# Tensor engine filler matmuls in the opening phase: helper moved and its trip condition narrowed

A Trainium2 kernel in raw Bass, reviewed for correctness before it was run.

## The reference

~~~python
import numpy as np
import jax
import jax.numpy as jnp
def _softmax(x, axis=-1):
    return jax.nn.softmax(x, axis=axis)
def _gelu(x):
    return jax.nn.gelu(x, approximate=True)
def _silu(x):
    return jax.nn.silu(x)
def _sigmoid(x):
    return jax.nn.sigmoid(x)
def _layernorm(x, axis=-1, eps=1e-05):
    m = jnp.mean(x, axis=axis, keepdims=True)
    v = jnp.var(x, axis=axis, keepdims=True)
    return (x - m) / jnp.sqrt(v + eps)
def _scatter_add(tgt, idx, src, axis=0):
    return tgt.at[idx].add(src)
def _segment_sum(src, seg, n):
    return jax.ops.segment_sum(src, seg, n)
kernel_name = 'mk_adaln_d1_jaxref_r8_9a4510'
def setup_inputs(seed: int=0):
    np.random.seed(seed)
    _w = jnp.asarray
    def _L0_attn_setup():
        import jax, jax.numpy as jnp
        import numpy as np
        D_MODEL = 128
        D_HEAD = 64
        EPS = 1e-06
        def _forward(x, norm_w, Wq, Wk, Wv, wi_w, wi_b, wf_w, wf_b, Wo, bo, Wout):
            B, T, d_model = x.shape
            d = Wq.shape[0]
            scale = 1.0 / jnp.sqrt(jnp.asarray(d, x.dtype))
            normed = x * jax.lax.rsqrt(jnp.mean(x * x, axis=-1, keepdims=True) + EPS) * norm_w
            q = jnp.einsum('btm,dm->btd', normed, Wq) * scale
            k = jnp.einsum('btm,dm->btd', normed, Wk) * scale
            v = jnp.einsum('btm,dm->btd', normed, Wv)
            zi = jnp.einsum('btm,m->bt', normed, wi_w[0]) + wi_b[0]
            zf = jnp.einsum('btm,m->bt', normed, wf_w[0]) + wf_b[0]
            o = jax.nn.sigmoid(jnp.einsum('btm,dm->btd', normed, Wo) + bo)
            qT = jnp.moveaxis(q, 1, 0)
            kT = jnp.moveaxis(k, 1, 0)
            vT = jnp.moveaxis(v, 1, 0)
            ziT = jnp.moveaxis(zi, 1, 0)
            zfT = jnp.moveaxis(zf, 1, 0)
            oT = jnp.moveaxis(o, 1, 0)
            C0 = jnp.zeros((B, d, d), x.dtype)
            n0 = jnp.zeros((B, d), x.dtype)
            m0 = jnp.full((B,), -jnp.inf, x.dtype)
            def step(carry, inp):
                C, n, m = carry
                q_t, k_t, v_t, zi_t, zf_t, o_t = inp
                m_t = jnp.maximum(zf_t + m, zi_t)
                i_p = jnp.exp(zi_t - m_t)
                f_p = jnp.exp(zf_t + m - m_t)
                C_t = f_p[:, None, None] * C + i_p[:, None, None] * (v_t[:, :, None] * k_t[:, None, :])
                n_t = f_p[:, None] * n + i_p[:, None] * k_t
                Cq = jnp.einsum('bij,bj->bi', C_t, q_t)
                denom = jnp.maximum(jnp.abs(jnp.sum(n_t * q_t, axis=-1, keepdims=True)), 1.0)
                h = o_t * Cq / denom
                return ((C_t, n_t, m_t), h)
            (C_f, n_f, m_f), hT = jax.lax.scan(step, (C0, n0, m0), (qT, kT, vT, ziT, zfT, oT))
            h = jnp.moveaxis(hT, 0, 1)
            out = x + jnp.einsum('btd,md->btm', h, Wout)
            return out
        key = jax.random.key(seed)
        ks = jax.random.split(key, 12)
        s = 0.02
        B, T = (8, 256)
        return {'x': jax.random.normal(ks[0], (B, T, D_MODEL), dtype=jnp.float32), 'norm_w': jnp.ones((D_MODEL,), dtype=jnp.float32), 'Wq': jax.random.normal(ks[1], (D_HEAD, D_MODEL), dtype=jnp.float32) * s, 'Wk': jax.random.normal(ks[2], (D_HEAD, D_MODEL), dtype=jnp.float32) * s, 'Wv': jax.random.normal(ks[3], (D_HEAD, D_MODEL), dtype=jnp.float32) * s, 'wi_w': jax.random.normal(ks[4], (1, D_MODEL), dtype=jnp.float32) * s, 'wi_b': jnp.zeros((1,), dtype=jnp.float32), 'wf_w': jax.random.normal(ks[5], (1, D_MODEL), dtype=jnp.float32) * s, 'wf_b': jnp.zeros((1,), dtype=jnp.float32), 'Wo': jax.random.normal(ks[6], (D_HEAD, D_MODEL), dtype=jnp.float32) * s, 'bo': jnp.zeros((D_HEAD,), dtype=jnp.float32), 'Wout': jax.random.normal(ks[7], (D_MODEL, D_HEAD), dtype=jnp.float32) * s}
    _L0_attn_in = _L0_attn_setup()
    def _L0_ffn_setup():
        import jax, jax.numpy as jnp
        import numpy as np
        HIDDEN = 128
        NUM_EXPERTS = 8
        TOP_K = 2
        B, S = (4, 128)
        key = jax.random.key(seed)
        ks = jax.random.split(key, 8)
        H, E = (HIDDEN, NUM_EXPERTS)
        sc = lambda fan_in: 1.0 / np.sqrt(fan_in)
        x = jax.random.normal(ks[0], (B, S, H), dtype=jnp.float32)
        Wr = jax.random.uniform(ks[1], (H, E), minval=-sc(H), maxval=sc(H), dtype=jnp.float32)
        br = jax.random.uniform(ks[2], (E,), minval=-sc(H), maxval=sc(H), dtype=jnp.float32)
        W1 = jax.random.uniform(ks[3], (E, H, 2 * H), minval=-sc(H), maxval=sc(H), dtype=jnp.float32)
        b1 = jax.random.uniform(ks[4], (E, 2 * H), minval=-sc(H), maxval=sc(H), dtype=jnp.float32)
        W2 = jax.random.uniform(ks[5], (E, 2 * H, H), minval=-sc(2 * H), maxval=sc(2 * H), dtype=jnp.float32)
        b2 = jax.random.uniform(ks[6], (E, H), minval=-sc(2 * H), maxval=sc(2 * H), dtype=jnp.float32)
        return {'x': x, 'Wr': Wr, 'br': br, 'W1': W1, 'b1': b1, 'W2': W2, 'b2': b2}
    _L0_ffn_in = _L0_ffn_setup()
    _L0_c = _w((lambda *s: np.random.randn(*s).astype(np.float32) * 0.05)(8, 128))
    _L0_wmod = _w((lambda *s: np.random.randn(*s).astype(np.float32) * 0.05)(128, 6 * 128) * 128 ** (-0.5))
    _d = {'L0_attn_x': _L0_attn_in['x'], 'L0_attn_norm_w': _L0_attn_in['norm_w'], 'L0_attn_Wq': _L0_attn_in['Wq'], 'L0_attn_Wk': _L0_attn_in['Wk'], 'L0_attn_Wv': _L0_attn_in['Wv'], 'L0_attn_wi_w': _L0_attn_in['wi_w'], 'L0_attn_wi_b': _L0_attn_in['wi_b'], 'L0_attn_wf_w': _L0_attn_in['wf_w'], 'L0_attn_wf_b': _L0_attn_in['wf_b'], 'L0_attn_Wo': _L0_attn_in['Wo'], 'L0_attn_bo': _L0_attn_in['bo'], 'L0_attn_Wout': _L0_attn_in['Wout'], 'L0_ffn_Wr': _L0_ffn_in['Wr'], 'L0_ffn_br': _L0_ffn_in['br'], 'L0_ffn_W1': _L0_ffn_in['W1'], 'L0_ffn_b1': _L0_ffn_in['b1'], 'L0_ffn_W2': _L0_ffn_in['W2'], 'L0_ffn_b2': _L0_ffn_in['b2'], 'L0_c': _L0_c, 'L0_wmod': _L0_wmod}
    _x0 = _d['L0_attn_x']
    _d['L0_attn_x'] = jax.random.normal(jax.random.fold_in(jax.random.key(seed), 1), (8, 512, 128), dtype=_x0.dtype)
    del _x0
    return _d
def reference(L0_attn_x, L0_attn_norm_w, L0_attn_Wq, L0_attn_Wk, L0_attn_Wv, L0_attn_wi_w, L0_attn_wi_b, L0_attn_wf_w, L0_attn_wf_b, L0_attn_Wo, L0_attn_bo, L0_attn_Wout, L0_ffn_Wr, L0_ffn_br, L0_ffn_W1, L0_ffn_b1, L0_ffn_W2, L0_ffn_b2, L0_c, L0_wmod):
    def _L0_attn_ref(x, norm_w, Wq, Wk, Wv, wi_w, wi_b, wf_w, wf_b, Wo, bo, Wout):
        import jax, jax.numpy as jnp
        import numpy as np
        D_MODEL = 128
        D_HEAD = 64
        EPS = 1e-06
        def _forward(x, norm_w, Wq, Wk, Wv, wi_w, wi_b, wf_w, wf_b, Wo, bo, Wout):
            B, T, d_model = x.shape
            d = Wq.shape[0]
            scale = 1.0 / jnp.sqrt(jnp.asarray(d, x.dtype))
            normed = x * jax.lax.rsqrt(jnp.mean(x * x, axis=-1, keepdims=True) + EPS) * norm_w
            q = jnp.einsum('btm,dm->btd', normed, Wq) * scale
            k = jnp.einsum('btm,dm->btd', normed, Wk) * scale
            v = jnp.einsum('btm,dm->btd', normed, Wv)
            zi = jnp.einsum('btm,m->bt', normed, wi_w[0]) + wi_b[0]
            zf = jnp.einsum('btm,m->bt', normed, wf_w[0]) + wf_b[0]
            o = jax.nn.sigmoid(jnp.einsum('btm,dm->btd', normed, Wo) + bo)
            qT = jnp.moveaxis(q, 1, 0)
            kT = jnp.moveaxis(k, 1, 0)
            vT = jnp.moveaxis(v, 1, 0)
            ziT = jnp.moveaxis(zi, 1, 0)
            zfT = jnp.moveaxis(zf, 1, 0)
            oT = jnp.moveaxis(o, 1, 0)
            C0 = jnp.zeros((B, d, d), x.dtype)
            n0 = jnp.zeros((B, d), x.dtype)
            m0 = jnp.full((B,), -jnp.inf, x.dtype)
            def step(carry, inp):
                C, n, m = carry
                q_t, k_t, v_t, zi_t, zf_t, o_t = inp
                m_t = jnp.maximum(zf_t + m, zi_t)
                i_p = jnp.exp(zi_t - m_t)
                f_p = jnp.exp(zf_t + m - m_t)
                C_t = f_p[:, None, None] * C + i_p[:, None, None] * (v_t[:, :, None] * k_t[:, None, :])
                n_t = f_p[:, None] * n + i_p[:, None] * k_t
                Cq = jnp.einsum('bij,bj->bi', C_t, q_t)
                denom = jnp.maximum(jnp.abs(jnp.sum(n_t * q_t, axis=-1, keepdims=True)), 1.0)
                h = o_t * Cq / denom
                return ((C_t, n_t, m_t), h)
            (C_f, n_f, m_f), hT = jax.lax.scan(step, (C0, n0, m0), (qT, kT, vT, ziT, zfT, oT))
            h = jnp.moveaxis(hT, 0, 1)
            out = x + jnp.einsum('btd,md->btm', h, Wout)
            return out
        return _forward(x, norm_w, Wq, Wk, Wv, wi_w, wi_b, wf_w, wf_b, Wo, bo, Wout)
    def _L0_ffn_ref(x, Wr, br, W1, b1, W2, b2):
        import jax, jax.numpy as jnp
        import numpy as np
        HIDDEN = 128
        NUM_EXPERTS = 8
        TOP_K = 2
        B, S = (4, 128)
        B_, S_, H = x.shape
        xf = x.reshape(-1, H)
        logits = xf @ Wr + br
        topk_w, topk_idx = jax.lax.top_k(logits, TOP_K)
        topk_w = jax.nn.softmax(topk_w, axis=-1)
        gate = jnp.sum(jax.nn.one_hot(topk_idx, NUM_EXPERTS, dtype=xf.dtype) * topk_w[..., None], axis=1)
        h = jax.nn.relu(jnp.einsum('th,ehf->etf', xf, W1) + b1[:, None, :])
        y = jnp.einsum('etf,efh->eth', h, W2) + b2[:, None, :]
        out = jnp.einsum('te,eth->th', gate, y)
        return out.reshape(B_, S_, H)
    x = L0_attn_x
    mod = (_silu(L0_c) @ L0_wmod).reshape(L0_c.shape[0], 6, 1, -1)
    sa, ca, ga, sb, cb, gb = (mod[:, 0], mod[:, 1], mod[:, 2], mod[:, 3], mod[:, 4], mod[:, 5])
    ga = (2 * (ga >= 0) - 1) * jnp.maximum(jnp.abs(ga), 0.25)
    gb = (2 * (gb >= 0) - 1) * jnp.maximum(jnp.abs(gb), 0.25)
    h = _layernorm(x, axis=-1) * (1 + ca) + sa
    x = x + ga * _L0_attn_ref(h, L0_attn_norm_w, L0_attn_Wq, L0_attn_Wk, L0_attn_Wv, L0_attn_wi_w, L0_attn_wi_b, L0_attn_wf_w, L0_attn_wf_b, L0_attn_Wo, L0_attn_bo, L0_attn_Wout)
    h = _layernorm(x, axis=-1) * (1 + cb) + sb
    x = x + gb * _L0_ffn_ref(h, L0_ffn_Wr, L0_ffn_br, L0_ffn_W1, L0_ffn_b1, L0_ffn_W2, L0_ffn_b2)
    return x
_drawn_inputs = setup_inputs
def setup_inputs(seed=0):
    import zlib
    import numpy as np
    out = dict(_drawn_inputs(seed))
    spreads = {'L0_attn_norm_w': (1.0, 0.6), 'L0_attn_bo': (0.0, 0.8)}
    factors = {'L0_attn_Wq': 8.0,
     'L0_attn_Wk': 8.0,
     'L0_attn_Wv': 8.0,
     'L0_attn_wi_w': 8.0,
     'L0_attn_wf_w': 8.0,
     'L0_attn_Wo': 8.0,
     'L0_attn_Wout': 8.0,
     'L0_ffn_br': 5.638,
     'L0_ffn_b1': 8.0,
     'L0_ffn_b2': 8.0}
    for name, (base, spread) in spreads.items():
        noise = np.random.default_rng([zlib.crc32(name.encode()), seed]).standard_normal(out[name].shape)
        drawn = base * np.exp(spread * noise) if base else spread * noise
        out[name] = jnp.asarray(drawn.astype(out[name].dtype))
    for name, factor in factors.items():
        out[name] = (out[name] * factor).astype(out[name].dtype)
    return out
~~~

## The kernel before

This version passed the check below.

Parts that the change does not touch are left out, as marked.

~~~python
import concourse.bass as bass
from concourse import mybir
from contextlib import ExitStack
def adaln_mlstm_moe_kernel(
    nc: bass.Bass,
    x_in: bass.AP,
    norm_w: bass.AP,
    Wq: bass.AP,
    Wk: bass.AP,
    Wv: bass.AP,
    wi_w: bass.AP,
    wi_b: bass.AP,
    wf_w: bass.AP,
    wf_b: bass.AP,
    Wo: bass.AP,
    bo: bass.AP,
    Wout: bass.AP,
    Wr: bass.AP,
    br: bass.AP,
    W1: bass.AP,
    b1: bass.AP,
    W2: bass.AP,
# ... lines 23 to 26 left out
):
# ... lines 28 to 30 left out
    ALU = mybir.AluOpType
    ACT = mybir.ActivationFunctionType
    P = 128
    B, T, D = x_in.shape
    DH = Wq.shape[0]
    E = Wr.shape[1]
    FF = W1.shape[2]
    NT = T // P
    NU = FF // P
    N = E * NU
    LAG = 3
    NMOD = wmod.shape[1] // D
    LN_EPS, RMS_EPS = 1e-5, 1e-6
    SCALE = float(DH) ** -0.5
    FAR = 1e30
    NZ = DH + 2
    NVO = NZ + DH
    NS = DH + 1
    LO = 32
    GK = LO + E
    R_C, R_B1, R_WI, R_WF, R_NORM, R_END = 0, B, B + E * NU, B + E * NU + 1, B + E * NU + 2, B + E * NU + 3
    WIDTH = [T - P * j for j in range(NT)]
    START = [sum(WIDTH[:j]) for j in range(NT)]
    NW = sum(WIDTH)
    CONSTS = 8 + E
    POOL_STEPS = (1, 8, 9, 10, 11, 12, 13, 14, 15)
    LAST_STEPS = (1, 4, 6, 8, 10, 12)
    ctx = ExitStack()
    with ctx:
        def sb(name, shape, dt=fp32):
            return ctx.enter_context(nc.sbuf_tensor(name, shape, dt))
        def sem(name):
            return ctx.enter_context(nc.semaphore(name))
        ident = sb("ident", [P, P])
        ones = sb("ones", [P, P])
        tri = sb("tri", [P, P])
        far = sb("far", [P, P])
# ... lines 68 to 151 left out
        bank = [ctx.enter_context(nc.psum_tensor(f"bank{k}", [P, 512], fp32)) for k in range(8)]
        up_bank, gate_bank, y_bank = bank[0:2], bank[2:4], bank[4]
        bA, bB, bC = bank[5], bank[6], bank[7]
        s_small = sem("s_small")
        s_wqko = sem("s_wqko")
# ... lines 157 to 308 left out
        def _(pool):
            g = nc.gpsimd
            pool.dma_start(vo_raw[0:DH, :], Wv).then_inc(s_wvo, 16)
            pool.dma_start(vo_raw[DH:2 * DH, :], Wo).then_inc(s_wvo, 16)
            g.memset(ident[:, :], 0.0).then_inc(s_pool, 1)
            g.memset(tri[:, :], 1.0).then_inc(s_pool, 1)
            g.memset(far[:, :], 0.0).then_inc(s_pool, 1)
            g.memset(minus_half[:, :], -0.5).then_inc(s_const, 1)
            g.memset(qz[0:DH, :].bitcast(fp32), 0.0).then_inc(s_const, 1)
            pool.wait_ge(s_pool, 3)
            g.affine_select(out=ident[:, :], in_=ident[:, :], compare_op=ALU.not_equal, fill=1.0, base=0,
                            pattern=[[-1, P]], channel_multiplier=1).then_inc(s_const, 1)
            g.memset(ones[:, :], 1.0).then_inc(s_const, 1)
            g.memset(mean_col[:, :], 1.0 / D).then_inc(s_const, 1)
            g.memset(neg_row[:, :], -3e38).then_inc(s_const, 1)
# ... lines 324 to 329 left out
            pool.wait_ge(s_const, CONSTS)
            def norm(k, b, first=False):
                wait_apart(pool, s_mv[k], b + 1)
                g.tensor_scalar(var_eps[k][:, :], mv[k][:, :, 1], LN_EPS, None, ALU.add).then_inc(s_ve[k], 1)
                if k == 0 and not first:
                    wait_apart(pool, s_xT, b)
                g.tensor_tensor(xn[k][:, :, :], row(x_all, b).rearrange("p (j d) -> p j d", j=NT),
# ... lines 337 to 342 left out
            def body(b, end, start, ahead, live):
                m1, m2 = b + 1, b + 2
                for t in range(LAG, N + LAG):
# ... lines 346 to 356 left out
                    if live(t - 1) and (t - 1) % N in pool_steps(live):
                        k = (t - 1) % 4
                        pool.wait_ge(s_hghi, b * N + t)
                        g.tensor_tensor(hg_lo[k][:, :], hg[k][:, :], hg_hi[k][:, :].bitcast(fp32), ALU.subtract).then_inc(s_lo_pool, 1)
            norm(0, 0, first=True)
            g.memset(sel, 0.0).then_inc(s_sel0, 1)
            pool.wait_ge(s_sel0, 1)
# ... lines 364 to 459 left out
        def _(dve):
# ... lines 461 to 470 left out
            dve.wait_ge(s_colsT, 1)
            v.tensor_copy(cols[:, :], bank[0][:, 0:R_END]).then_inc(s_cols, 1)
            dve.wait_ge(s_tanhc, 1)
            v.scalar_tensor_tensor(silu_c[:, :], tanh_c[:, :], 1.0, cols[:, R_C:R_C + B], ALU.add, ALU.mult).then_inc(s_silu, 1)
# ... lines 475 to 478 left out
            nw = cols[:, R_NORM:R_NORM + 1]
            v.tensor_scalar(wqk[:, :], bank[1][:, 0:2 * DH], nw, SCALE, ALU.mult, ALU.mult)
            v.tensor_scalar(wvzo[:, 0:DH], bank[2][:, 0:DH], nw, None, ALU.mult)
            v.tensor_scalar(wvzo[:, DH:NZ], cols[:, R_WI:R_WF + 1], nw, None, ALU.mult)
            v.tensor_scalar(wvzo[:, NZ:NVO], bank[2][:, DH:2 * DH], nw, None, ALU.mult)
            v.tensor_copy(woutT[:, :], bank[3][0:DH, 0:D]).then_inc(s_proj, 1)
            dve.wait_ge(s_mod, 1)
            md = bank[4][:, 0:NMOD * B].rearrange("p (m b) -> p m b", m=NMOD)
            for m in (3, 0):
                v.tensor_scalar(mods[:, m, :], md[:, m, :], 0.5, None, ALU.mult)
                last = v.tensor_scalar(mods[:, m + 1, :], md[:, m + 1, :], 0.5, 1.0, ALU.mult, ALU.add)
            last.then_inc(s_mods, 1)
            for n, m in enumerate((2, 5)):
                v.tensor_scalar(sign_g[:, n, :], md[:, m, :], 0.0, 1.0, ALU.is_ge, ALU.mult)
                v.tensor_scalar(mods[:, m, :], md[:, m, :], 0.5, 0.25, ALU.mult, ALU.max)
                last = v.tensor_scalar(mag_g[:, n, :], md[:, m, :], -0.5, 0.25, ALU.mult, ALU.max)
            last.then_inc(s_dve0, 1)
            dve.wait_ge(s_dve0, 1)
            v.tensor_scalar(sign_g[:, :, :], sign_g[:, :, :], 2.0, -1.0, ALU.mult, ALU.add)
            v.tensor_tensor(mag_g[:, 0, :], mag_g[:, 0, :], mods[:, 2, :], ALU.max)
            v.tensor_tensor(mag_g[:, 1, :], mag_g[:, 1, :], mods[:, 5, :], ALU.max).then_inc(s_dve0, 1)
            dve.wait_ge(s_dve0, 2)
            v.tensor_tensor(mods[:, 2, :], sign_g[:, 0, :], mag_g[:, 0, :], ALU.mult)
            v.tensor_tensor(mods[:, 5, :], sign_g[:, 1, :], mag_g[:, 1, :], ALU.mult).then_inc(s_dve0, 1)
            dve.wait_ge(s_const, CONSTS)
            def row_diag():
                dve.wait_ge(s_dve0, 3)
                v.tensor_tensor(diag_ga[:, :, :], ident[:, :].unsqueeze(1).to_broadcast([P, B, D]),
                                bcast(mods[:, 2, :], D), ALU.mult).then_inc(s_diag, 1)
            def row_weights():
                dve.wait_ge(s_gab, 2)
                for n in range(2):
                    v.scalar_tensor_tensor(wout_ga[:, 4 * n:4 * n + 4, :],
                                           bank[n][0:DH, :].rearrange("p (b d) -> p b d", b=4), 0.5,
                                           woutT[:, :].unsqueeze(1).to_broadcast([DH, 4, D]),
                                           ALU.mult, ALU.mult).then_inc(s_wga, 1)
            def b2_parts():
                dve.wait_ge(s_sel0, 3)
                v.tensor_copy(sel_r[:, :, :], sel).then_inc(s_sel, 1)
                v.memset(b2_hi[:, :].bitcast(fp32), 0.0)
                v.memset(b2_lo[:, :].bitcast(fp32), 0.0).then_inc(s_b2z, 1)
                dve.wait_ge(s_b2z, 1)
                dve.wait_ge(s_b2, 32)
                v.tensor_copy(b2_hi[0:E, :], b2_raw[0:E, :])
                v.tensor_copy(b2_hi[LO:LO + E, :], b2_raw[LO:LO + E, :]).then_inc(s_b2h, 1)
                dve.wait_ge(s_b2h, 1)
                v.tensor_tensor(b2_lo[0:E, :], b2_raw[0:E, :], b2_hi[0:E, :].bitcast(fp32), ALU.subtract).then_inc(s_b2l, 1)
            def scores_times_weights(m, j):
                src = (bC[:, 0:T], bA[:, 0:WIDTH[1]], bC[:, 0:WIDTH[2]], bA[:, WIDTH[1]:T])[j]
                dve.wait_ge(s_E, m * NT + (1, 2, 4, 3)[j])
                dve.wait_ge(s_S, m * NT + (1, 3, 4, 3)[j])
                w = ew[:, START[j]:START[j] + WIDTH[j]]
                v.tensor_tensor(w, w, src, ALU.mult).then_inc(s_P, 1)
            def body(b, end, start, ahead, live, first=False):
                m1, m2 = b + 1, b + 2
                def middle(t):
                    if end:
                        if t == 3:
                            dve.wait_ge(s_den, m1 * 2 + 2)
                            v.reciprocal(rden[:, :], den[:, :]).then_inc(s_rd, 1)
                        if t == 6:
                            wait_apart(dve, s_x1, m1 + 1)
                            norm_stats(1, m1)
                        if t == 11:
                            dve.wait_ge(s_lgp, m1 + 1)
                            v.tensor_tensor(lg[:, :, :], bC[:, 0:NT * E].rearrange("p (j e) -> p j e", j=NT),
                                            br_bc[:, :].unsqueeze(1).to_broadcast([P, NT, E]), ALU.add).then_inc(s_lg, 1)
                        if t == 12:
                            dve.wait_ge(s_mx, m1 + 1)
                            v.tensor_tensor(top_d[:, :], mx[:, :, 1], mx[:, :, 0], ALU.subtract).then_inc(s_td, 1)
                            for j in range(NT):
                                last = v.max_index(ix[:, j, :], mx[:, j, :], lg[:, j, :])
                            last.then_inc(s_ix, 1)
                        if t == 13:
                            dve.wait_ge(s_te, m1 + 1)
                            v.tensor_scalar(top_s[:, :], top_e2[:, :], 1.0, None, ALU.add).then_inc(s_ts, 1)
                            dve.wait_ge(s_ix, m1 + 1)
                            v.tensor_tensor(gate_a[:, :, :], iota_b, ix[:, :, 0:1].to_broadcast([P, NT, E]), ALU.is_equal)
                            v.tensor_tensor(gate_b[:, :, :], iota_b, ix[:, :, 1:2].to_broadcast([P, NT, E]), ALU.is_equal)
                    if start:
                        if t == 7:
                            dve.wait_ge(s_qkT, m2 + 1)
                            v.tensor_tensor(kk[0:DH, :], bB[DH:2 * DH, :], kk[DH:2 * DH, :].bitcast(fp32), ALU.subtract)
                            v.tensor_tensor(qq[DH:2 * DH, :], bB[0:DH, :], qq[0:DH, :].bitcast(fp32), ALU.subtract).then_inc(s_kqlo, 1)
                        if t == 8:
                            v.tensor_copy(qz[DH:2 * DH, :], qq[0:DH, :]).then_inc(s_qz, 1)
                        if t == 9:
                            dve.wait_ge(s_rms, m2 + 1)
                            v.tensor_tensor(rms2[:, :], rms[:, :], rms[:, :], ALU.mult).then_inc(s_rms2, 1)
                            v.reciprocal(rms_inv[:, :], rms[:, :])
                            v.tensor_copy(vs[:, :, DH], rms[:, :])
                    if ahead and t == 4:
                        norm_stats(0, b + 3)
                def after(t):
                    if end:
                        if t == 3:
                            dve.wait_ge(s_rd, m1 + 1)
                            v.tensor_tensor(hh[:, :, :], uh[:, :, :], bcast(rden[:, :], DH), ALU.mult).then_inc(s_hh, 1)
                        if t == 5:
                            dve.wait_ge(s_x1p, m1 + 1)
                            v.tensor_tensor(row(x_all, m1), row(x_all, m1), bC[:, :], ALU.add).then_inc(s_x1, 1)
                        if t == 6:
                            norm_aggr(1, m1)
                        if t == 11:
                            wait_apart(dve, s_lg, m1 + 1)
                            for j in range(NT):
                                last = v.max(mx[:, j, :], lg[:, j, :])
                            last.then_inc(s_mx, 1)
                        if t == 13:
                            dve.wait_ge(s_ts, m1 + 1)
                            v.reciprocal(top_g[:, 0, :], top_s[:, :]).then_inc(s_g1, 1)
                    if end and t == 13:
                        dve.wait_ge(s_g1, m1 + 1)
                        v.tensor_tensor(top_g[:, 1, :], top_g[:, 0, :], top_e2[:, :], ALU.mult).then_inc(s_g2, 1)
                        v.tensor_tensor(gate_a[:, :, :], gate_a[:, :, :], bcast(top_g[:, 0, :], E), ALU.mult)
                        dve.wait_ge(s_g2, m1 + 1)
                        v.tensor_tensor(gate_b[:, :, :], gate_b[:, :, :], bcast(top_g[:, 1, :], E), ALU.mult).then_inc(s_gab2, 1)
                        dve.wait_ge(s_gab2, m1 + 1)
                        v.tensor_tensor(gates[:, :, :], gate_a[:, :, :], gate_b[:, :, :], ALU.add).then_inc(s_gates, 1)
                    if start:
                        if t == 7:
                            dve.wait_ge(s_ms, m2 + 1)
                            v.tensor_scalar(ms_eps[:, :], bA[:, 0:NT], RMS_EPS, None, ALU.add).then_inc(s_mse, 1)
                        if t == 9:
                            dve.wait_ge(s_vz, m2 + 1)
                            for j in range(NT):
                                last = v.scalar_tensor_tensor(zo[:, j, :], vzo(j, NZ, NVO), rms[:, j:j + 1],
                                                              bo_bc[:, :], ALU.mult, ALU.add)
                            last.then_inc(s_zo, 1)
                            dve.wait_ge(s_vz, m2 + 1)
                            for j in range(NT):
                                last = v.scalar_tensor_tensor(zg[:, j, :], vzo(j, DH, NZ), rms[:, j:j + 1],
                                                              zb_bc[:, :], ALU.mult, ALU.add)
                            last.then_inc(s_z, 1)
                            wait_apart(dve, s_z, m2 + 1)
                            v.tensor_tensor_scan(zp[:, :], ones[:, 0:NT - 1], zg[:, 0:NT - 1, 1], 0.0, ALU.mult, ALU.add).then_inc(s_zp, 1)
                            dve.wait_ge(s_rms2, m2 + 1)
                            for h in range(2):
                                last = v.tensor_tensor(vs[:, 2 * h:2 * h + 2, 0:DH], vz[h][:, :, 0:DH],
                                                       bcast(rms2[:, 2 * h:2 * h + 2], DH), ALU.mult)
                            last.then_inc(s_v, 1)
                        if t == 11:
                            dve.wait_ge(s_F, m2 + 1)
                            v.tensor_tensor(a_col[:, :], zg[:, :, 0], bA[:, F0:F0 + NT], ALU.subtract).then_inc(s_a, 1)
                        if t == 12:
                            dve.wait_ge(s_aT, m2 + 1)
                            v.tensor_tensor_scan(m_row[0:1, :], bA[0:1, :], neg_row[0:1, :], -3e38, ALU.max, ALU.max).then_inc(s_M, 1)
                        if t == 13:
                            dve.wait_ge(s_Mb, m2 + 1)
                            v.tensor_tensor(mb[:, :, :], bB[:, :].rearrange("p (j t) -> p j t", j=NT),
                                            far[:, :].unsqueeze(1).to_broadcast([P, NT, P]), ALU.add).then_inc(s_mask, 1)
                        if t in (14, 15):
                            scores_times_weights(m2, t - 14)
                        if t == 16:
                            scores_times_weights(m2, 3)
                            scores_times_weights(m2, 2)
                    if ahead and t == 4:
                        if first:
                            dve.wait_ge(s_xn[0], 1)
                        norm_aggr(0, b + 3)
                for t in range(LAG, N + LAG):
                    if live(t):
                        n, k = t % N, t % 4
                        dve.wait_ge(s_gb, b * E + (t // NU + 1))
                        dve.wait_ge(s_hid, b * N + (t + 1))
                        v.tensor_tensor(hg[k][:, :], hid[k][:, :], gate_bank[n // NU % 2][:, :], ALU.mult).then_inc(s_hg, 1)
                    if t == N - 1 and end:
                        dve.wait_ge(s_ghi, m1 + 1)
                        v.tensor_tensor(row(gateT, m1)[LO:LO + E, :], gate_bank[0][0:E, :],
                                        row(gateT, m1)[0:E, :].bitcast(fp32), ALU.subtract).then_inc(s_glo, 1)
                    middle(t)
                    if live(t - 1) and (t - 1) % N not in pool_steps(live):
                        k = (t - 1) % 4
                        dve.wait_ge(s_hghi, b * N + t)
                        v.tensor_tensor(hg_lo[k][:, :], hg[k][:, :], hg_hi[k][:, :].bitcast(fp32), ALU.subtract).then_inc(s_lo_dve, 1)
                    after(t)
                    if first and t == 6:
                        row_diag()
                    if first and t == 17:
                        row_weights()
                    if first and t == 10:
                        b2_parts()
                if start:
                    dve.wait_ge(s_pv, m2 + 1)
                    v.tensor_tensor(den[:, :], pv[:, :, DH], rms_inv[:, :], ALU.max).then_inc(s_den, 1)
                    dve.wait_ge(s_th, m2 + 1)
                    v.scalar_tensor_tensor(uh[:, :, :], th[:, :, :], 1.0, pv[:, :, 0:DH], ALU.add, ALU.mult)
                    dve.wait_ge(s_den, m2 * 2 + 1)
                    v.scalar_tensor_tensor(den[:, :], pv[:, :, DH], -1.0, den[:, :], ALU.mult, ALU.max).then_inc(s_den, 1)
                if live(N - 1):
                    dve.wait_ge(s_yT, b + 1)
                    v.tensor_tensor(row(x_all, b), row(x_all, b), bC[:, :], ALU.add).then_inc(s_o, 1)
            F0 = 8
            pv = bA[:, 0:NT * NS].rearrange("p (j n) -> p j n", j=NT)
            vz = [k[:, 0:2 * NVO].rearrange("p (j n) -> p j n", j=2) for k in (bA, bB)]
            iota_b = iota_e[:, :].unsqueeze(1).to_broadcast([P, NT, E])
            dve.wait_ge(s_bc, 80)
            dve.wait_ge(s_x_row1, 16)
            body(-2, False, True, True, lambda n: False, first=True)
            dve.wait_ge(s_x_rest, 16)
            body(-1, True, True, True, lambda n: n >= N)
            with dve.Fori(0, B - 3) as b:
                body(b, True, True, True, lambda n: True)
            last_turns(body)
        @block.tensor
        def _(pe):
            t_ = nc.tensor
            pe.wait_ge(s_const, 3)
            pe.wait_ge(s_small, 80)
            t_.transpose(bank[0][:, 0:R_END], small_rows[:, :], ident[0:R_END, 0:R_END]).then_inc(s_colsT, 1)
            pe.wait_ge(s_wqko, 48)
            pe.wait_ge(s_wvo, 32)
            t_.transpose(bank[1][:, 0:2 * DH], qk_raw[:, :], ident[:, :])
            t_.transpose(bank[2][:, 0:2 * DH], vo_raw[:, :], ident[:, :])
            t_.transpose(bank[3][0:DH, 0:D], wout_raw[:, :], ident[:, :]).then_inc(s_wT, 1)
            pe.wait_ge(s_silu, 1)
            pe.wait_ge(s_wmod, 16)
            for m in range(NMOD):
                last = t_.matmul(bank[4][:, m * B:(m + 1) * B], wmod_sb[:, m * D:(m + 1) * D], silu_c[:, :], start=True, stop=True)
            last.then_inc(s_mod, 1)
            pe.wait_ge(s_proj, 1)
            pe.wait_ge(s_const, CONSTS)
            def row_weights(n):
                pe.wait_ge(s_diag, 1)
                t_.matmul(bank[n][:, :], ones[:, :], diag_ga[:, 4 * n:4 * n + 4, :].rearrange("p b d -> p (b d)"),
                          start=True, stop=True).then_inc(s_gab, 1)
            def scores(j, dst):
                t_.matmul(dst, kk[:, j * P:(j + 1) * P], qq[:, j * P:T], start=True, stop=False)
                t_.matmul(dst, kk[:, j * P:(j + 1) * P], qz[:, j * P:T], start=False, stop=True).then_inc(s_S, 1)
            def chain(b, end, start, t):
                m1, m2 = b + 1, b + 2
                if end:
                    if t == 4:
                        pe.wait_ge(s_hga, m1 + 1)
                        pe.wait_ge(s_rd, m1 + 1)
                        for j in range(NT):
                            t_.matmul(bC[:, j * P:(j + 1) * P], h_ga[:, j * P:(j + 1) * P], ident[:, :], start=j == 0, stop=False,
                                      is_transpose=True, skip_group_check=True)
                        wait_apart(pe, s_hh, m1 + 1)
                        for j in range(NT):
                            last = t_.transpose(bB[0:DH, j * P:(j + 1) * P], hh[:, j, :], ident[:, :])
                        last.then_inc(s_hhT, 1)
                    if t == 5:
                        wait_apart(pe, s_hhc, m1 + 1)
                        wg = wout_ga[:, :, :].rearrange("p b d -> p (b d)")[:, bass.ds(m1 * D, D)]
                        for j in range(NT):
                            last = t_.matmul(bC[:, j * P:(j + 1) * P], hhT[:, j * P:(j + 1) * P], wg, start=False, stop=j == NT - 1,
                                             skip_group_check=True)
                        last.then_inc(s_x1p, 1)
                if start:
                    if t == 4:
                        pe.wait_ge(s_xn[0], m2 + 1)
                        if end:
                            pe.wait_ge(s_den, m1 * 2 + 2)
                        for j in range(NT):
                            last = t_.transpose(bA[:, j * P:(j + 1) * P], xn[0][:, j, :], ident[:, :])
                        last.then_inc(s_xT, 1)
                    if t == 6:
                        pe.wait_ge(s_hT, m2 + 1)
                        t_.matmul(bB[:, :], wqk[:, :], hT[:, :], start=True, stop=True).then_inc(s_qk, 1)
                    if t == 7:
                        pe.wait_ge(s_sq, m2 + 1)
                        for j in range(NT):
                            last = t_.matmul(bA[:, j:j + 1], sq[:, j * P:(j + 1) * P], mean_col[:, :], start=True, stop=True)
                        last.then_inc(s_ms, 1)
                if end:
                    if t == 9:
                        pe.wait_ge(s_xn[1], m1 + 1)
                        for j in range(NT):
                            last = t_.transpose(bC[:, j * P:(j + 1) * P], xn[1][:, j, :], ident[:, :])
                        last.then_inc(s_x2T, 1)
                if start:
                    if t == 11:
                        pe.wait_ge(s_v, m2 + 1)
                        pe.wait_ge(s_z, m2 + 1)
                        pe.wait_ge(s_zo, m2 + 1)
                        F = bA[:, F0:F0 + NT]
                        t_.matmul(F, tri[:, :], zg[:, :, 1], start=True, stop=False, skip_group_check=True)
                        pe.wait_ge(s_zp, m2 + 1)
                        t_.matmul(F[:, 1:NT], ones[:, :], zp[:, :], start=False, stop=True, skip_group_check=True).then_inc(s_F, 1)
                    if t == 12:
                        pe.wait_ge(s_a, m2 + 1)
                        for j in range(NT):
                            last = t_.transpose(bA[0:1, j * P:(j + 1) * P], a_col[:, j:j + 1], ident[:, :])
                        last.then_inc(s_aT, 1)
                        if end:
                            pe.wait_ge(s_lg, m1 + 1)
                        pe.wait_ge(s_qz, m2 + 1)
                        scores(0, bC[:, 0:T])
                    if t == 13:
                        pe.wait_ge(s_zo, m2 + 1)
                        pe.wait_ge(s_M, m2 + 1)
                        t_.matmul(bB[:, :], ones[0:1, :], m_row[0:1, :], start=True, stop=True).then_inc(s_Mb, 1)
                    if t == 14:
                        scores(1, bA[:, 0:WIDTH[1]])
                        scores(3, bA[:, WIDTH[1]:T])
                    if t == 16:
                        wait_apart(pe, s_P, m2 * NT + 1)
                        scores(2, bC[:, 0:WIDTH[2]])
                    if t == 18:
                        pe.wait_ge(s_P, m2 * NT + NT)
                        for q in range(NT):
                            for j in range(q + 1):
                                o = START[j] + (q - j) * P
                                last = t_.matmul(bA[:, q * NS:(q + 1) * NS], ew[:, o:o + P], vs[:, j, :], start=j == 0, stop=j == q)
                        last.then_inc(s_pv, 1)
            def keep_busy(n):
                for _ in range(n):
                    t_.matmul(bank[3][:, 0:P], ident[:, :], ones[:, :], start=True, stop=True)
            def body(b, end, start, ahead, live, first=False, opening=False):
                for t in range(LAG, N + LAG):
                    if first or opening and t < N - 1:
                        keep_busy(2)
                    if opening and t == 5:
                        pe.wait_ge(s_wga, 2)
                    if live(t):
                        n = t % N
                        e, u = divmod(n, NU)
                        own = b if t < N else b + 1
                        if opening and t == N:
                            pe.wait_ge(s_wlo, 2)
                            pe.wait_ge(s_h2lo, 1)
                        if t == N and not opening:
                            wait_apart(pe, s_h2lo, own + 1)
                        if not (opening and t < N + 2):
                            pe.wait_ge(s_hid, b * N + (t - 1))
                        w_hi, w_lo = (w[:, e, u * P:(u + 1) * P] for w in (w1_hi, w1_lo))
                        hx, hl, dst = row(h2_hi, own), row(h2_lo, own), up_bank[n % 2][:, :]
                        t_.matmul(dst, w_hi, hx, start=True, stop=False)
                        t_.matmul(dst, w_lo, hx, start=False, stop=False)
                        t_.matmul(dst, w_hi, hl, start=False, stop=True).then_inc(s_up, 1)
                    if t == (N - 2 if opening else N - 1) and end:
                        pe.wait_ge(s_gates, b + 2)
                        if live(N - 1):
                            wait_apart(pe, s_hg, b * N + (N - 2))
                        for k in range(NT):
                            last = t_.transpose(gate_bank[0][0:E, k * P:(k + 1) * P], gates[:, k, :], ident[:, :])
                        last.then_inc(s_gT, 1)
                    if live(t - LAG):
                        n, k = (t - LAG) % N, (t - LAG) % 4
                        e, u = divmod(n, NU)
                        w_hi, w_lo = w2_hi[:, e, u, :], w2_lo[:, e, u, :]
                        pe.wait_ge(s_hghi, b * N + (n + 1))
                        t_.matmul(y_bank[:, :], w_hi, hg_hi[k][:, :], start=n == 0, stop=False)
                        t_.matmul(y_bank[:, :], w_lo, hg_hi[k][:, :], start=False, stop=False)
                        if n == 0:
                            t_.matmul(y_bank[:, :], b2_hi[:, :], row(gateT, b), start=False, stop=False)
                            t_.matmul(y_bank[:, :], b2_lo[:, :], row(gateT, b), start=False, stop=False)
                        if n in pool_steps(live):
                            pe.wait_ge(s_lo_pool, b * los(N - 1, True) + los(n, True, pool_steps(live)))
                        else:
                            pe.wait_ge(s_lo_dve, b * los(N - 1, False) + los(n, False, pool_steps(live)))
                        t_.matmul(y_bank[:, :], w_hi, hg_lo[k][:, :], start=False, stop=n == N - 1).then_inc(s_dn, 1)
                    if live(t) and t % NU == 0:
                        own, e = (b, t // NU) if t < N else (b + 1, t // NU - E)
                        if t == N:
                            wait_apart(pe, s_glo, own + 1)
                        elif not (opening and t < N + 3):
                            wait_apart(pe, s_hg, b * N + (t - 2))
                        t_.matmul(gate_bank[e % 2][:, :], sel_r[:, e, :], row(gateT, own), start=True, stop=True).then_inc(s_gb, 1)
                    if t == 9 and start:
                        wait_apart(pe, s_kqlo, b + 3)
                        pe.wait_ge(s_mse, b + 3)
                        for j in range(NT):
                            last = t_.matmul(vzo(j, 0, NVO), hT[:, j * P:(j + 1) * P], wvzo[:, :], start=True, stop=True)
                        last.then_inc(s_vz, 1)
                    if t == 11 and end:
                        pe.wait_ge(s_h2hi, b + 2)
                        for j in range(NT):
                            last = t_.matmul(bC[:, j * E:(j + 1) * E], h2T[:, j * P:(j + 1) * P], wr_sb[:, :], start=True, stop=True)
                        last.then_inc(s_lgp, 1)
                    chain(b, end, start, t)
                    if first and t in (8, 10):
                        row_weights((t - 8) // 2)
                if live(N - 1):
                    pe.wait_ge(s_ysb, b + 1)
                    for k in range(NT):
                        last = t_.transpose(bC[:, k * P:(k + 1) * P], y_sb[:, k * P:(k + 1) * P], ident[:, :])
                    last.then_inc(s_yT, 1)
            F0 = 8
            body(-2, False, True, True, lambda n: False, first=True)
            pe.wait_ge(s_bc, 80)
            pe.wait_ge(s_sel, 2)
            pe.wait_ge(s_b2l, 1)
            body(-1, True, True, True, lambda n: n >= N, opening=True)
            with pe.Fori(0, B - 3) as b:
                body(b, True, True, True, lambda n: True)
            last_turns(body)
_INS = ["L0_attn_x", "L0_attn_norm_w", "L0_attn_Wq", "L0_attn_Wk", "L0_attn_Wv", "L0_attn_wi_w", "L0_attn_wi_b",
        "L0_attn_wf_w", "L0_attn_wf_b", "L0_attn_Wo", "L0_attn_bo", "L0_attn_Wout", "L0_ffn_Wr", "L0_ffn_br",
        "L0_ffn_W1", "L0_ffn_b1", "L0_ffn_W2", "L0_ffn_b2", "L0_c", "L0_wmod"]
def kernel(**inputs):
    import numpy as _np
    import concourse.bacc as _bacc
    from concourse import mybir as _mybir
    from concourse.bass_utils import run_bass_kernel_spmd as _run
    nc = _bacc.Bacc("TRN2", target_bir_lowering=False, num_devices=1)
    arrays, args = {}, []
    for name in _INS:
        a = _np.ascontiguousarray(inputs[name])
        arrays[f"in_{name}_dram"] = a
        args.append(nc.dram_tensor(f"in_{name}_dram", a.shape, _mybir.dt.from_np(a.dtype), kind="ExternalInput").ap())
    shape = inputs["L0_attn_x"].shape
    args.append(nc.dram_tensor("out_0_dram", shape, _mybir.dt.float32, kind="ExternalOutput").ap())
    adaln_mlstm_moe_kernel(nc, *args)
    r = _run(nc, [arrays], core_ids=[0])
    return r.results[0]["out_0_dram"]
~~~

## The change

The tensor engine runs throwaway matmuls into a spare PSUM bank while the pipeline fills, so that its clock stays up before real work arrives. This version defines that helper at the top of the tensor block. It also starts the filler two trips later in the first body, so the first transposes of the normalised input are not queued behind throwaway work. Filler in the second, opening body is unchanged.

~~~diff
--- before.py
+++ after.py
@@ -682,8 +682,11 @@
             last_turns(body)
         @block.tensor
         def _(pe):
             t_ = nc.tensor
+            def keep_busy(n):
+                for _ in range(n):
+                    t_.matmul(bank[3][:, 0:P], ident[:, :], ones[:, :], start=True, stop=True)
             pe.wait_ge(s_const, 3)
             pe.wait_ge(s_small, 80)
             t_.transpose(bank[0][:, 0:R_END], small_rows[:, :], ident[0:R_END, 0:R_END]).then_inc(s_colsT, 1)
             pe.wait_ge(s_wqko, 48)
@@ -781,14 +784,11 @@
                             for j in range(q + 1):
                                 o = START[j] + (q - j) * P
                                 last = t_.matmul(bA[:, q * NS:(q + 1) * NS], ew[:, o:o + P], vs[:, j, :], start=j == 0, stop=j == q)
                         last.then_inc(s_pv, 1)
-            def keep_busy(n):
-                for _ in range(n):
-                    t_.matmul(bank[3][:, 0:P], ident[:, :], ones[:, :], start=True, stop=True)
             def body(b, end, start, ahead, live, first=False, opening=False):
                 for t in range(LAG, N + LAG):
-                    if first or opening and t < N - 1:
+                    if first and t > 4 or opening and t < N - 1:
                         keep_busy(2)
                     if opening and t == 5:
                         pe.wait_ge(s_wga, 2)
                     if live(t):
~~~

## The check

The check is the build for the chip, then a run in the instruction-level simulator with its race detector on. The run must end, and the outputs must be finite and agree with the reference within bounds. The ways it can end:

A. it passes
B. a data race: two accesses to the same memory (SBUF, PSUM or DRAM) that nothing orders, a PSUM bank conflict among them
C. a semaphore race: a wait that different increments can meet, or an increment or clear that is not ordered with a wait and can change what the wait sees
D. deadlock or hang: instructions wait on each other for ever, whether the build finds the cycle, the simulator stops, or the run times out
E. NaN or inf turns up in an output or on the way
F. wrong values: finite, but they differ from the reference by more than the check allows
G. a read of memory that was never written or still holds another tile's data, or an access out of bounds
H. the build refuses the kernel: no space, an operand or instruction that the hardware rules do not allow, or a check of the builder such as low-precision accumulation
I. the chip stops the program with an error

## The review, before the run

**What changes in the instruction stream.** N = E * NU = 8 * 2 = 16 and LAG = 3, so each body runs t = 3..18. The new condition parses as `(first and t > 4) or (opening and t < N - 1)`. The first body drops `keep_busy(2)` at t = 3 and t = 4, going from 32 filler matmuls to 28. The opening body keeps 24 (t = 3..14). No other call exists, so moving the `def` emits nothing. `t_` is assigned above the new position, and `bank`, `P`, `ident` and `ones` come from the enclosing function.

**Semaphores.** `keep_busy` contains no wait and no `then_inc`. Every increment and wait value on every engine is therefore as before. The waits `pe.wait_ge(s_proj, 1)` and `pe.wait_ge(s_const, CONSTS)` stand before the body and remain. No ordering edge is lost and no new circular wait can form.

**First work after the removed matmuls.** With b = -2, end = False and live always False, t = 3 now emits nothing on the tensor engine. At t = 4, `pe.wait_ge(s_xn[0], m2 + 1)` waits for 1, which `norm(0, 0, first=True)` on Pool supplies without any filler. The four transposes into bA (bank[5]) follow. bank[5] has no earlier tensor-engine writer and no reader in the shown prologue, which uses banks 0 to 4.

**Consecutive waits.** The waits on s_proj, s_const and s_xn[0] now reach one transpose with no matmul between them. Earlier the first two landed on a filler matmul. Three plain waits in a row already build: s_v, s_z, s_zo before the F matmul at t = 11, and s_bc, s_sel, s_b2l before the opening body. This closes most of the build suspicion, although the helper `wait_apart` is out of view.

**bank[3].** Its prologue use is the transpose of `wout_raw`, read by DVE in `v.tensor_copy(woutT[:, :], bank[3][0:DH, 0:D]).then_inc(s_proj, 1)`. The tensor engine waits on s_proj before any filler, and filler now begins later still. The next real use is as gate_bank[1], a full 512-column matmul with `start=True, stop=True`. The Trainium skill's PSUM page says such a first matmul clears the written-bits of its bank and quadrants and overwrites. Nothing depends on bits or data left by the four removed matmuls.

**Unwritten reads.** Nothing reads the filler result: DVE reads bank[3] only for `woutT` and later as gate_bank[1], after a full write. No NaN can enter through the missing writes.

**Other banks in the first body.** `row_weights` writes bank[0] and bank[1] at t = 8 and 10 after s_diag. That signal comes late in the DVE stream, after `cols` and `wqk` have been read, and s_proj also precedes it. bank[4] holds the modulation product until its DVE readers finish. Its next writer is the y accumulation in the steady loop, untouched.

**Operands.** `ident` and `ones` are covered by the s_const wait for all remaining filler. `wqk`, `wvzo` and `woutT` are covered by s_proj, which the tensor engine still takes before trip 3.

**Timing.** The tensor engine can reach its s_xn wait sooner. The transposes still need xn, and s_xT fires only after them, so consumers see the same order. Per the skill's TensorE page, an idle array runs at a gated lower clock. That costs time and not values.

**Numerics.** No value that reaches the output is computed differently.

**Least trusted place.** It is the three waits merging onto the t = 4 transpose, together with the hidden scalar-engine code, which could only suffer if it had relied on tensor-engine delay instead of a semaphore. The earlier version passed the race detector, and no edge has been removed.

Chances: A 96%, B 1%, C 0.5%, D 0.5%, E 0.3%, F 0.5%, G 0.4%, H 0.6%, I 0.2%.

Forecast: A

## The result

The version passed the check.

## An earlier try

An earlier version of this change failed with a data race:

~~~text
PsumBankConflict: PSUM bank conflict (core 0): PE WRITE(bank3) and the earlier DVE READ(bank3) both use PSUM bank 3, partitions 0-31, and nothing orders them: the earlier instruction is DVE instruction #15 and engine PE is only synchronized with DVE instructions through #2. Two engines may not access one 2048-byte PSUM bank within the same 32-partition quadrant at the same time, reads included and whether or not their bytes overlap (here partitions 0-63 on DVE and 0-127 on PE): the bank is one single-ported RAM per partition and the hardware does not arbitrate. On trn2 the NEFF runs to completion and NRT reports TRAINIUM_NC_ERROR_TYPE_PSUM_COLLISION (NRT_EXEC_COMPLETED_WITH_ERR, code 1004), a colliding read can return corrupted data and a colliding Activation or DVE write is mostly dropped; measured for every pairing of a PE write, an Activation read or write and a DVE read or write in one block, clean across quadrants and across banks. Order the two with a semaphore wait, or put them on different banks. (neuron-cc's scheduler fences such pairs, in a pass concourse does not run; Tile serializes the accesses to each PSUM bank.)
[cut]
~~~

From that version to this one:

~~~diff
--- before.py
+++ after.py
@@ -693,20 +693,18 @@
             pe.wait_ge(s_wvo, 32)
             t_.transpose(bank[1][:, 0:2 * DH], qk_raw[:, :], ident[:, :])
             t_.transpose(bank[2][:, 0:2 * DH], vo_raw[:, :], ident[:, :])
             t_.transpose(bank[3][0:DH, 0:D], wout_raw[:, :], ident[:, :]).then_inc(s_wT, 1)
             pe.wait_ge(s_silu, 1)
             pe.wait_ge(s_wmod, 16)
             for m in range(NMOD):
                 last = t_.matmul(bank[4][:, m * B:(m + 1) * B], wmod_sb[:, m * D:(m + 1) * D], silu_c[:, :], start=True, stop=True)
             last.then_inc(s_mod, 1)
-            pe.wait_ge(s_const, CONSTS)
-            keep_busy(2)
             pe.wait_ge(s_proj, 1)
             pe.wait_ge(s_const, CONSTS)
             def row_weights(n):
                 pe.wait_ge(s_diag, 1)
                 t_.matmul(bank[n][:, :], ones[:, :], diag_ga[:, 4 * n:4 * n + 4, :].rearrange("p b d -> p (b d)"),
                           start=True, stop=True).then_inc(s_gab, 1)
             def scores(j, dst):
                 t_.matmul(dst, kk[:, j * P:(j + 1) * P], qq[:, j * P:T], start=True, stop=False)
                 t_.matmul(dst, kk[:, j * P:(j + 1) * P], qz[:, j * P:T], start=False, stop=True).then_inc(s_S, 1)
@@ -783,19 +781,19 @@
                     if t == 18:
                         pe.wait_ge(s_P, m2 * NT + NT)
                         for q in range(NT):
                             for j in range(q + 1):
                                 o = START[j] + (q - j) * P
                                 last = t_.matmul(bA[:, q * NS:(q + 1) * NS], ew[:, o:o + P], vs[:, j, :], start=j == 0, stop=j == q)
                         last.then_inc(s_pv, 1)
             def body(b, end, start, ahead, live, first=False, opening=False):
                 for t in range(LAG, N + LAG):
-                    if first and t > 3 or opening and t < N - 1:
+                    if first and t > 4 or opening and t < N - 1:
                         keep_busy(2)
                     if opening and t == 5:
                         pe.wait_ge(s_wga, 2)
                     if live(t):
                         n = t % N
                         e, u = divmod(n, NU)
                         own = b if t < N else b + 1
                         if opening and t == N:
                             pe.wait_ge(s_wlo, 2)
~~~

## Which parts matter

Each of these was run through the same check:

- the change without its part at lines 785 to 790 (from `def keep_busy(n):`) of the kernel before: passed the check

## Why

**bank[3], the one buffer the filler writes.** `keep_busy` issues `t_.matmul(bank[3][:, 0:P], ident[:, :], ones[:, :], start=True, stop=True)` over all 128 partitions. In the prologue the same bank holds the transposed `wout_raw`. DVE reads it with `v.tensor_copy(woutT[:, :], bank[3][0:DH, 0:D]).then_inc(s_proj, 1)`, on partitions 0 to 63.

The increment rides on the reading copy itself. The tensor engine takes `pe.wait_ge(s_proj, 1)` before `body(-2, False, True, True, lambda n: False, first=True)`, and every call of `keep_busy` stands inside `body`. So every filler write comes after that read.

**The slip that breaks it.** The earlier try decides this. After the modulation matmuls it placed `pe.wait_ge(s_const, CONSTS)`, then `keep_busy(2)`, and only then `pe.wait_ge(s_proj, 1)`. The visible `s_const` increments are Pool's, on constant fills. They make `ident` and `ones` valid, but they do not order DVE's read of bank[3].

The tool reported a tensor-engine write of bank 3 against an earlier DVE read on partitions 0-63. It said PE was "only synchronized with DVE instructions through #2", while the read was #15. The partition range matches `bank[3][0:DH, 0:D]` with DH = 64. Synchronisation through #2 fits the wait on `s_silu`, but that match is an inference, because some DVE lines are left out.

From that try to this version only two things change. The early wait and filler go, and `t > 3` becomes `t > 4`. Both trip conditions lie behind the wait on `s_proj`, so the removal accounts for the reported race. `t > 3` without the early filler was not run.

**Moving the helper.** A Python `def` emits no instruction. The run without the part at lines 785 to 790 keeps the old condition and defines the same function twice; it passed. It emits the same tensor-engine stream as the kernel before. It therefore shows that the early definition is harmless, and says nothing about the new condition. The full change passing covers that.

**The trips removed.** N is 16 and LAG is 3, so trips run from 3 to 18. The first body's filler now covers trips 5 to 18, 28 matmuls instead of 32. The opening body still covers trips 3 to 14, 24 matmuls. The filler carries no wait and no increment, so no semaphore count moves.

At trip 4 the transposes into bA follow `pe.wait_ge(s_xn[0], m2 + 1)`, a wait for 1. It holds them until the normalised input exists, whether filler precedes them or not.

**The hand-over to the gates.** bank[3] becomes gate_bank[1]. Its first gate matmul is in the opening body at trip 18, where e = 18 // 2 - 8 = 1. Opening filler stopped at trip 14 on the same engine, and the gate matmul writes all 512 columns with `start=True`. No filler value reaches a reader.

**What stays open.** No timing is shown, so whether the narrower filler is faster is not settled.

## On a chip

The pass says nothing of speed: the Trainium skill's TensorE page describes an array clock that halves after an idle window of about 3.4 µs, and whether the remaining 28 filler matmuls of the first body hold it up was not run on a chip. For correctness, the code orders the filler's bank[3] writes after the DVE read by a semaphore and not by timing, so nothing shown suggests a different result there.

## The review in hindsight

The forecast was right, and the deciding step was the one on bank[3]: "The tensor engine waits on s_proj before any filler, and filler now begins later still." That is the ordering whose absence made the earlier try fail.

The closing emphasis was less well placed. It named the three waits ahead of the trip-4 transpose, together with the hidden scalar-engine code, as the least trusted place, while the margin lay in where `keep_busy` may first be called. With the helper defined above the prologue, a call above `pe.wait_ge(s_proj, 1)` becomes possible. The `woutT` copy on DVE shows what such a call, placed after the transpose of `wout_raw`, could collide with. The review had both lines but did not say how near that edge the move comes.

## What to carry to other kernels

Throwaway matmuls still write a real PSUM bank, so list every other engine's earlier reader or writer of that bank and find the wait that orders the filler after each one before moving the filler earlier. A semaphore that makes the operands valid need not free the destination: in the earlier try `s_const` covered `ident` and `ones`, while of the tensor engine's prologue waits only the one on `s_proj` covered DVE's read of bank[3]. When a helper is hoisted, check each call against the waits, since the position of the definition emits nothing.
